# A change to a kernel

A Trainium2 kernel in Tile. Each change is traced through the code before it is run; then its result is given, and at the end why.

## The inputs

The reference program's inputs, by name, type and shape:

~~~text
L0_attn_x: float32 [16, 256, 128]
L0_attn_gamma: float32 [1, 1, 128]
L0_attn_beta: float32 [1, 1, 128]
L0_attn_w_qkv: float32 [128, 384]
L0_attn_w_out: float32 [128, 128]
L0_attn_b_out: float32 [128]
L0_ffn_gate_w: float32 [8, 128]
L0_ffn_w1: float32 [8, 128, 128]
L0_ffn_w2: float32 [8, 128, 128]
L0_ffn_w3: float32 [8, 128, 128]
L0_ffn_sw1: float32 [128, 128]
L0_ffn_sw2: float32 [128, 128]
L0_ffn_sw3: float32 [128, 128]
L0_ffn_expert_bias: float32 [8]
L1_attn_Wq: float32 [128, 1024]
L1_attn_Wk: float32 [128, 1024]
L1_attn_Wv: float32 [128, 1024]
L1_attn_Wo: float32 [1024, 128]
L1_attn_Kq: float32 [16, 64, 64]
L1_attn_Kk: float32 [16, 64, 64]
L1_ffn_Wqkv: float32 [6, 128, 3072]
L1_ffn_q_scale: float32 [6, 64]
L1_ffn_k_scale: float32 [6, 64]
L1_ffn_Wo: float32 [6, 1024, 128]
L1_ffn_ln_g: float32 [6, 128]
L1_ffn_ln_b: float32 [6, 128]
L1_ffn_W1: float32 [6, 128, 682]
L1_ffn_b1: float32 [6, 682]
L1_ffn_W2: float32 [6, 341, 128]
L1_ffn_b2: float32 [6, 128]
~~~

## The kernel

This version passes the check below. Parts that the changes do not touch are left out, as marked.

~~~python
import heapq
from contextlib import ExitStack
from functools import partial
from itertools import zip_longest
import concourse.bass as bass
import concourse.tile as tile
from concourse import mybir
from concourse._compat import with_exitstack
F32 = mybir.dt.float32
I32 = mybir.dt.int32
AF = mybir.ActivationFunctionType
ALU = mybir.AluOpType
AX = mybir.AxisListType
PSUM = bass.MemoryType.PSUM
P = 128
NSEQ = 16
SEQ = 256
TPS = SEQ // P
SPU = 2
NU = NSEQ // SPU
TPU = SPU * TPS
UT = SPU * SEQ
DEPTH = 6
HEADS = 16
DH = 64
WIN = 32
QB = 64
KB = QB + WIN
XW = WIN + SEQ + 1
NB = P // WIN
AHEAD = 3
NEXP = 8
INNER = HEADS * DH
DI = 341
FCH = [(0, 128), (128, 128), (256, 85)]
EPS = 1e-5
FEPS = 1e-12
class Buf:
    def __init__(self, kind):
        self.kind, self.left, self.t, self.slot = kind, 0, None, None
class Step:
    def __init__(self, eng, work, fn, after, takes, uses, rank, table, count):
        self.eng, self.work, self.fn, self.rank = eng, work, fn, rank
        self.count = count
        self.takes, self.uses, self.table = takes, uses, table
        self.next, self.wait = [], 0
        for b in (*takes, *uses):
            b.left += 1
        for s in after:
            s.next.append(self)
            self.wait += 1
class Plan:
    LAG = {"pe": 0.25, "act": 0.15, "dve": 0.12, "pool": 0.15, "sp": 2.0}
    SWITCH = 1.3
    BLOCK, SPAN = 256, 3.6
    def __init__(self, slots):
        self.slots, self.steps, self.tick = slots, [], 0
        self.free = {k: list(range(len(v))) for k, v in slots.items()}
    def step(self, eng, work, fn, after=(), takes=(), uses=(), rank=0, table=None, count=0):
        after = [a for a in after if a is not None]
        s = Step(eng, work, fn, after, takes, uses, rank, table, count)
        self.steps.append(s)
        return s
# ... lines 64 to 69 left out
        half, pair = self.free["half"], self.free["pair"]
# ... lines 71 to 79 left out
    def _give(self, b):
        if b.kind != "bank":
            self.free[b.kind].append(b.slot)
            return
        p, h = b.slot
        half = self.free["half"]
        if (p, 1 - h) in half:
            half.remove((p, 1 - h))
            self.free["pair"].append(p)
        else:
            half.append(b.slot)
    def run(self):
        self.free["half"] = []
        at = {}
        ready = {}
        events = []
        count = 0
# ... lines 97 to 177 left out
    def _dense(self, s, now, past, events):
        room = self.BLOCK - s.count
        for t, c in reversed(past):
            room -= c
            if room < 0:
                wait = t + self.SPAN - s.work
                if wait > now + 1e-6:
                    self.unique -= 1
                    heapq.heappush(events, (wait, self.unique, None))
                    return True
                return False
        return False
    def _fits(self, kinds, k):
        want = kinds.count(k)
        if k == "bank":
            return want <= len(self.free["half"]) + 2 * len(self.free["pair"])
        return want <= len(self.free[k])
class Part:
    pass
def interleave(parts):
    for _ in zip_longest(*parts):
        pass
@with_exitstack
def tile_kernel(ctx: ExitStack, tc: tile.TileContext, a: dict, out: bass.AP):
    nc = tc.nc
    pe, act, dve, pool, sp = nc.tensor, nc.scalar, nc.vector, nc.gpsimd, nc.sync
    const = ctx.enter_context(tc.tile_pool(name="const", bufs=1))
    res = ctx.enter_context(tc.tile_pool(name="res", bufs=1))
    small = ctx.enter_context(tc.tile_pool(name="small", bufs=4))
    def load(pl, shape, src, name, **kw):
        t = pl.tile(shape, F32, name=name, tag=name, **kw)
        sp.dma_start(out=t, in_=src)
        return t
    def load_bc(pl, n, src, name, **kw):
        t = pl.tile([P, n], F32, name=name, tag=name, **kw)
        sp.dma_start(out=t, in_=src.partition_broadcast(P))
        return t
    ident = load(const, [P, P], a["c_ident"], "ident")
    nhalf = const.tile([P, 1], F32, name="nhalf")
    pool.memset(nhalf, -0.5)
    ones_mean = const.tile([P, P], F32, name="ones_mean")
    pool.memset(ones_mean, 1.0 / P)
    def bc(ap, shape, axis):
        return ap.unsqueeze(axis).to_broadcast(shape)
    def rsqrt(o, i, n):
        pool.tensor_tensor(o, i, nhalf.to_broadcast([P, n]), ALU.pow)
    def layernorm(dst, src, n):
        st = small.tile([P, n, 6], F32, name="ln_st", tag=f"ln_st{n}")
        mv = small.tile([P, n, 2], F32, name="ln_mv", tag=f"ln_mv{n}")
        ve = small.tile([P, n], F32, name="ln_ve", tag=f"ln_ve{n}")
        rs = small.tile([P, n], F32, name="ln_rs", tag=f"ln_rs{n}")
# ... lines 229 to 233 left out
        for j in range(n):
# ... lines 235 to 237 left out
            )
    def transpose4(ps, src, n):
        for j in range(n):
            pe.transpose(ps[:, j * P : (j + 1) * P], src[:, j, :], ident)
    def unit_dram(t, u):
        return t[u * SPU : (u + 1) * SPU].rearrange("s (t p) d -> p (s t) d", p=P)
    dr = ctx.enter_context(tc.tile_pool(name="dr", bufs=1, space=bass.MemoryType.DRAM))
    keep = [dr.tile([P, UT], F32, name=f"keep{u}", tag=f"keep{u}") for u in range(NU)]
    xs = [
        res.tile([P, SPU, XW], F32, name=f"xs{u}", tag=f"xs{u}") for u in range(NU)
# ... lines 248 to 250 left out
    wp = ctx.enter_context(tc.tile_pool(name="wp", bufs=1))
    def load_attn_weights(wp, i):
        w = {}
        w["qkv"] = load(wp, [P, 3 * INNER], a["L1_ffn_Wqkv"][i], "d_wqkv")
        w["o"] = load(
            wp, [P, 8, P], a["L1_ffn_Wo"][i].rearrange("(c p) d -> p c d", p=P), "d_wo"
        )
        w["sc"] = load_bc(wp, 4 * DH, a["qk_scale"][i], "d_sc")
        return w
    def load_ffn_weights(wp, i):
        w = {}
        w["1"] = load(wp, [P, 2 * DI], a["L1_ffn_W1"][i], "d_w1")
        w["2"] = wp.tile([P, 3, P], F32, name="d_w2")
        sp.dma_start(
            out=w["2"][:, 0:2, :],
            in_=a["L1_ffn_W2"][i, 0:256].rearrange("(c p) d -> p c d", p=P),
        )
        sp.dma_start(out=w["2"][:85, 2, :], in_=a["L1_ffn_W2"][i, 256:DI])
        w["b"] = load(wp, [P, 9], a["d_bias"][i], "d_bias")
        return w
    abc = ctx.enter_context(ExitStack())
    xres = abc.enter_context(tc.tile_pool(name="xres", bufs=1))
    xu = [xres.tile([P, TPU, P], F32, name=f"xu{u}", tag=f"xu{u}") for u in range(NU)]
    with ExitStack() as st:
        wa = st.enter_context(tc.tile_pool(name="wa", bufs=1))
        sa = st.enter_context(tc.tile_pool(name="sa", bufs=2))
        pa = st.enter_context(tc.tile_pool(name="pa", bufs=8, space=PSUM))
        def ps():
            return pa.tile([P, 512], F32, name="pa_t", tag="pa")
        xin = []
        def load_x(u):
            t = sa.tile([P, TPU, P], F32, name="xin", bufs=3)
            sp.dma_start(out=t, in_=unit_dram(a["L0_attn_x"], u))
            xin.append(t)
# ... lines 285 to 288 left out
        wo = load(wa, [P, P], a["L0_attn_w_out"], "a_wo")
# ... lines 290 to 292 left out
        for u in range(NU):
# ... lines 294 to 296 left out
            xn = sa.tile([P, TPU, P], F32, name="a_xn")
# ... lines 298 to 300 left out
            xnT = sa.tile([P, UT], F32, name="a_xnT")
# ... lines 302 to 304 left out
            mk = small.tile([P, SPU], F32, name="a_mk")
# ... lines 306 to 308 left out
            ek = sa.tile([P, UT], F32, name="a_ek")
            sk = small.tile([P, SPU], F32, name="a_sk")
# ... lines 311 to 316 left out
            rk = small.tile([P, SPU], F32, name="a_rk")
# ... lines 318 to 320 left out
            qT = sa.tile([P, UT], F32, name="a_qT")
# ... lines 322 to 328 left out
            v4 = sa.tile([P, TPU, P], F32, name="a_v4")
# ... lines 330 to 332 left out
            ek4 = sa.tile([P, TPU, P], F32, name="a_ek4")
            act.copy(ek4.rearrange("p j d -> p (j d)"), pe_k)
            pc = ps()
            cx = sa.tile([P, SPU, P], F32, name="a_cx")
# ... lines 337 to 352 left out
            oT = sa.tile([P, UT], F32, name="a_oT")
# ... lines 354 to 360 left out
            y4 = sa.tile([P, TPU, P], F32, name="a_y4")
# ... lines 362 to 366 left out
    with ExitStack() as st:
        wb = st.enter_context(tc.tile_pool(name="wb", bufs=1))
        sb = st.enter_context(tc.tile_pool(name="sb", bufs=3))
        pb = st.enter_context(tc.tile_pool(name="pb", bufs=8, space=PSUM))
        NE1 = NEXP + 1
        def ps():
            return pb.tile([P, 512], F32, name="pb_t", tag="pb")
# ... lines 374 to 379 left out
        for u in range(NU):
# ... lines 381 to 383 left out
            xt = sb.tile([P, UT], F32, name="b_xT")
# ... lines 385 to 391 left out
            sc = sb.tile([P, TPU, NEXP], F32, name="b_sc")
# ... lines 393 to 395 left out
            bs = sb.tile([P, TPU, NEXP], F32, name="b_bs")
            dve.tensor_tensor(bs, sc, bc(eb, [P, TPU, NEXP], 1), ALU.add)
            sh = [P, TPU, NEXP, NEXP]
            gt = sb.tile(sh, F32, name="b_gt")
            eq = sb.tile(sh, F32, name="b_eq")
# ... lines 401 to 405 left out
            rank = sb.tile([P, TPU, NEXP], F32, name="b_rank")
            dve.tensor_reduce(rank, gt, AX.X, ALU.add)
            s1 = sb.tile([P, TPU, NE1], F32, name="b_s1")
# ... lines 409 to 412 left out
            s2 = sb.tile([P, TPU, NE1], F32, name="b_s2")
            dve.tensor_tensor(s2, s1, s1, ALU.mult)
            r4 = sb.tile([P, TPU, P], F32, name="b_r4")
            for j in range(TPU):
                py = ps()
                xj = xt[:, j * P : (j + 1) * P]
                for g in range(3):
# ... lines 420 to 427 left out
                    h = sb.tile([P, 3, P], F32, name="b_h")
# ... lines 429 to 442 left out
                    hT = sb.tile([P, 3 * P], F32, name="b_hT")
# ... lines 444 to 452 left out
    with ExitStack() as st:
        wc = st.enter_context(tc.tile_pool(name="wc", bufs=1))
        wf = {}
        for nm in ("q", "k"):
            wf[nm] = wc.tile([P, INNER], F32, name=f"c_wf{nm}", tag=f"c_wf{nm}")
        with ExitStack() as pre:
            sp_ = pre.enter_context(tc.tile_pool(name="c_pre", bufs=1))
            pp_ = pre.enter_context(tc.tile_pool(name="c_pps", bufs=2, space=PSUM))
            for nm in ("q", "k"):
                wT = load(sp_, [P, 8, P], a[f"c_w{nm}T"], f"c_w{nm}T")
                kb = sp_.tile([P, 8, P], F32, name=f"c_kb{nm}", tag=f"c_kb{nm}")
# ... lines 464 to 467 left out
                for hf in range(2):
                    pw = pp_.tile([P, 512], F32, name="c_pw")
# ... lines 470 to 475 left out
        wv = load(wc, [P, INNER], a["L1_attn_Wv"], "c_wv")
        wo = load(
            wc, [P, 8, P], a["L1_attn_Wo"].rearrange("(c p) d -> p c d", p=P), "c_wo"
        )
        tri = load(wc, [P, 3 * P], a["c_tri"], "c_tri")
        sc_ = st.enter_context(tc.tile_pool(name="sc", bufs=2))
        pf_ = st.enter_context(tc.tile_pool(name="pf", bufs=2, space=PSUM))
        pt_ = st.enter_context(tc.tile_pool(name="pt", bufs=2, space=PSUM))
        po_ = st.enter_context(tc.tile_pool(name="po", bufs=1, space=PSUM))
        def ps2():
            return pf_.tile([P, 1024], F32, name="pf_t", tag="pf")
        def ps1():
            return pt_.tile([P, 512], F32, name="pt_t", tag="pt")
        def features(q):
            q.va = sc_.tile([P, TPS, HEADS, DH + 1], F32, name="c_va")
# ... lines 491 to 493 left out
            for t in range(TPS):
# ... lines 495 to 500 left out
                for nm in ("q", "k"):
# ... lines 502 to 506 left out
                    mx = sc_.tile([P, HEADS], F32, name="c_mx")
                    mn = sc_.tile([P, HEADS], F32, name="c_mn")
                    dve.tensor_reduce(mx, f3, AX.X, ALU.max)
                    dve.tensor_reduce(mn, f3, AX.X, ALU.min)
                    e = sc_.tile([P, HEADS, 2, DH], F32, name="c_e")
# ... lines 512 to 515 left out
                    sm = sc_.tile([P, 2 * HEADS], F32, name="c_sm")
# ... lines 517 to 520 left out
                    for g in range(4):
                        if t == 0:
                            q.fT[nm, g] = sc_.tile(
# ... lines 524 to 536 left out
        def combine(q):
            y = sc_.tile([P, TPS, HEADS, DH], F32, name="c_y", bufs=1)
            for g in range(4):
                po = po_.tile([P, 2, 512], F32, name="c_po")
                for k in range(4):
# ... lines 542 to 549 left out
                    A = sc_.tile([P, 3 * P], F32, name="c_A", bufs=3)
# ... lines 551 to 565 left out
                z = sc_.tile([P, TPS, 4], F32, name="c_z")
# ... lines 567 to 573 left out
            for t in range(TPS):
                j = q.s * TPS + t
                yT = sc_.tile([P, 8, P], F32, name="c_yT")
# ... lines 577 to 604 left out
        before = None
        for u in range(NU):
            px = ps1()
            transpose4(px, xu[u], TPU)
            xt = sc_.tile([P, UT], F32, name="c_xT")
            act.copy(xt, px)
            r4 = sc_.tile([P, TPU, P], F32, name="c_r4")
# ... lines 612 to 618 left out
    with ExitStack() as st:
        wps = [wp, st.enter_context(tc.tile_pool(name="wp2", bufs=1))]
        wps = [wp, st.enter_context(tc.tile_pool(name="wp2", bufs=1))]
        cd = st.enter_context(tc.tile_pool(name="cd", bufs=1))
        sd = st.enter_context(tc.tile_pool(name="sd", bufs=4))
        pp = st.enter_context(tc.tile_pool(name="pp", bufs=1, space=PSUM))
        def several(pl, n, shape, name):
            return [pl.tile(shape, F32, name=f"{name}{k}", tag=f"{name}{k}") for k in range(n)]
        win = cd.tile([P, TPS, 2 * WIN], F32, name="d_win")
# ... lines 628 to 633 left out
        slots = {
# ... lines 635 to 637 left out
            "va": several(cd, 2, [P, NB, 8, DH + 1], "d_va"),
# ... lines 639 to 643 left out
            "y": several(cd, 2, [P, 8, 2, DH], "d_y"),
            "oT": several(cd, 2, [P, 8, SEQ], "d_oT"),
# ... lines 646 to 651 left out
        for va in slots["va"]:
            pool.memset(va[:, :, :, DH : DH + 1], 1.0)
        plan = Plan(slots)
        step = plan.step
        def heads(ap):
            return ap.rearrange("p (h d) -> p h d", d=DH)
        def swapped(ap):
            return ap.rearrange("p (h x d) -> p h x d", x=2, d=DH // 2)[:, :, ::-1, :]
        def inv_norm(x, n):
            dve.tensor_scalar(x, x, 1e-24, None, ALU.max)
            y = sd.tile([P, n], F32, name="d_ny")
            t = sd.tile([P, n], F32, name="d_nt")
            dve.tensor_scalar(
                y.bitcast(I32), x.bitcast(I32), -0.5, 1597463007.0, ALU.mult, ALU.add
            )
            for _ in range(3):
                dve.tensor_tensor(t, y, y, ALU.mult)
                dve.scalar_tensor_tensor(t, t, -0.5, x, ALU.mult, ALU.mult)
                dve.scalar_tensor_tensor(y, t, 1.5, y, ALU.add, ALU.mult)
            return y
        def projections(q, t):
# ... lines 673 to 675 left out
            t1s, adds, reds = [], [], []
            def product(qk, pj):
                for hf in range(2):
                    c = qk * INNER + hf * 512
                    pe.matmul(
                        pj.t[:, hf * 512 : (hf + 1) * 512], lhsT=xj,
                        rhs=q.w["qkv"][:, c : c + 512], start=True, stop=True,
                    )
            def first(qk, pj, t1):
                cc = slice(qk * DH, (qk + 1) * DH)
                dve.tensor_tensor(
                    t1.t, heads(pj.t), bc(q.lay.tab[:, 0, t, cc], hs, 1), ALU.mult
                )
            def second(qk, pj, t2):
                cc = slice(qk * DH, (qk + 1) * DH)
                h4 = [P, HEADS, 2, DH // 2]
                dve.tensor_tensor(
                    t2.t.rearrange("p h (x d) -> p h x d", x=2), swapped(pj.t),
                    bc(q.lay.tab[:, 1, t, cc].rearrange("p (x d) -> p x d", x=2), h4, 1),
                    ALU.mult,
                )
            def squares(qk, sq):
                if qk == 0:
                    o.ss = sd.tile([P, 2, HEADS], F32, name="d_ss")
                dve.tensor_reduce(o.ss[:, qk, :], sq.t, AX.X, ALU.add)
            def norms():
                o.rn = inv_norm(o.ss.rearrange("p g h -> p (g h)"), 2 * HEADS)
            def scale(qk, t1):
                pool.tensor_tensor(
                    t1.t, t1.t, bc(o.rn[:, qk * HEADS : (qk + 1) * HEADS], hs, 2), ALU.mult
                )
            def turn(t1, pz):
                for c in range(8):
                    pe.transpose(
                        pz.t[:, c * P : (c + 1) * P],
                        t1.t[:, 2 * c : 2 * c + 2, :].rearrange("p h d -> p (h d)"), ident,
                    )
            def put(dst, off, pz):
                act.copy(
                    dst.t[:, :, off : off + P], pz.t.rearrange("p (c n) -> p c n", n=P)
                )
            for qk in range(2):
                pj, sq, t1, t2 = Buf("pair"), Buf("sq"), Buf("t1"), Buf("t2")
                mm = step(
                    "pe", 1.76, partial(product, qk, pj), [*q.ready, *q.loaded, q.gate(t)],
                    [pj], rank=rank, count=8,
# ... lines 722 to 727 left out
                a1 = step("dve", 1.14, partial(first, qk, pj, t1), [mm, q.tabbed], [t1], [pj], rank)
# ... lines 729 to 758 left out
        def attention(q, t):
# ... lines 760 to 762 left out
            pS, e, va, eT, y = Buf("pair"), Buf("e"), Buf("va"), Buf("eT"), Buf("y")
            def scores(g):
                for c in (2 * g, 2 * g + 1):
                    for par in range(2):
                        r = slice(par * DH, (par + 1) * DH)
                        s0 = par * 512 + c * 2 * WIN
                        for b in range(NB):
                            k0 = t * P + b * WIN
                            pe.matmul(
                                pS.t[b * WIN : (b + 1) * WIN, s0 : s0 + 2 * WIN],
                                lhsT=qT.t[r, c, b * WIN : (b + 1) * WIN],
                                rhs=kT.t[r, c, k0 : k0 + 2 * WIN],
                                start=True, stop=True,
                            )
            def mask():
                s3 = pS.t.rearrange("p (h k) -> p h k", k=2 * WIN)
                dve.tensor_tensor(s3, s3, bc(win[:, t, :], [P, HEADS, 2 * WIN], 1), ALU.add)
            def top():
                o.m = sd.tile([P, HEADS], F32, name="d_m")
                dve.tensor_reduce(
                    o.m, pS.t.rearrange("p (h k) -> p h k", k=2 * WIN), AX.X, ALU.max
                )
            def below():
                dve.tensor_tensor(
                    e.t.rearrange("p c a k -> p a c k"),
                    pS.t.rearrange("p (a c k) -> p a c k", a=2, k=2 * WIN),
                    bc(o.m.rearrange("p (a c) -> p a c", a=2), [P, 2, 8, 2 * WIN], 3),
                    ALU.subtract,
                )
            def exps():
                ef = e.t.rearrange("p c a k -> p (c a k)")
                act.activation(ef, ef, AF.Exp)
            def values(b2, pv):
                wv = q.w["qkv"][:, 2 * INNER :].rearrange("p (c a d) -> p a c d", a=2, d=DH)
                for j in range(2):
                    x0 = t * P + (2 * b2 + j) * WIN
                    for par in range(2):
                        pe.matmul(
                            pv.t[par * DH : (par + 1) * DH, j * 512 : (j + 1) * 512],
                            lhsT=q.x[:, x0 : x0 + 2 * WIN], rhs=wv[:, par, :, :],
                            start=True, stop=True,
                        )
            def put_values(b2, pv):
                act.copy(
                    va.t[:, 2 * b2 : 2 * b2 + 2, :, 0:DH],
                    pv.t.rearrange("p (j c d) -> p j c d", j=2, d=DH),
                )
            def turn(src, pz):
                for c in range(8):
                    pe.transpose(
                        pz.t[:, c * P : (c + 1) * P],
                        src.t[:, c, :, :].rearrange("p a k -> p (a k)"), ident,
                    )
            def mix(hh, g, po):
                for k in (2 * g, 2 * g + 1):
                    c = 4 * hh + k
                    for par in range(2):
                        r = slice(par * DH, (par + 1) * DH)
                        s0 = par * 512 + k * (DH + 1)
                        for b in range(NB):
                            pe.matmul(
                                po.t[b * WIN : (b + 1) * WIN, s0 : s0 + DH + 1],
                                lhsT=eT.t[r, c, b * WIN : (b + 1) * WIN],
                                rhs=va.t[r, b, c, :], start=True, stop=True,
                            )
            def divide(hh, po):
                o4 = po.t.rearrange("p (a n) -> p a n", a=2)[:, :, : 4 * (DH + 1)].rearrange(
                    "p a (k d) -> p a k d", d=DH + 1
                )
                z = sd.tile([P, 2, 4], F32, name="d_z")
                dve.reciprocal(z, o4[:, :, :, DH])
                dve.tensor_tensor(
                    y.t[:, 4 * hh : 4 * hh + 4, :, :].rearrange("p k a d -> p a k d"),
                    o4[:, :, :, 0:DH], bc(z, [P, 2, 4, DH], 3), ALU.mult,
                )
            def put_out(pz):
                act.copy(
                    q.oT.t[:, :, t * P : (t + 1) * P],
                    pz.t.rearrange("p (c n) -> p c n", n=P),
                )
# ... lines 843 to 850 left out
            mk = step("dve", 1.15, mask, sc, [], [pS], rank)
            tp = step("dve", 1.15, top, [mk], [], [pS], rank)
            be = step("dve", 1.15, below, [tp], [e], [pS], rank)
            ex = step("act", 0.98, exps, [be], [], [e], rank, ("exp", 0))
            q.soft.append(be)
            vs = []
            for b2 in range(NB // 2):
                pv = Buf("pair")
                v = step(
                    "pe", 1.94, partial(values, b2, pv), [*q.ready, *q.loaded, sc[-1]], [pv], [], rank, count=16,
                )
                vs.append(
                    step(
                        "act", 0.97, partial(put_values, b2, pv), [v],
                        [] if b2 else [va], [pv] + ([va] if b2 else []), rank,
                    )
                )
            pz = Buf("pair")
            te = step("pe", 0.88, partial(turn, e, pz), [ex], [pz], [e], rank, count=16)
# ... lines 870 to 873 left out
            ds = []
            for hh in range(2):
                po = Buf("pair")
                mx = []
                for g in range(2):
                    mx.append(
                        step(
                            "pe", 0.38, partial(mix, hh, g, po), [pe_, *vs, *mx], [] if g else [po],
                            [eT, va] + ([po] if g else []), rank, count=64,
                        )
                    )
                ds.append(
                    step(
                        "dve", 0.85, partial(divide, hh, po), mx,
                        [] if hh else [y], [po] + ([y] if hh else []), rank,
                    )
                )
            py = Buf("pair")
            ty = step("pe", 0.88, partial(turn, y, py), ds, [py], [y], rank, count=16)
            if t == 0:
                q.oT = Buf("oT")
            q.outs.append(
                step(
                    "act", 0.97, partial(put_out, py), [ty],
                    [] if t else [q.oT], [py] + ([q.oT] if t else []), rank,
                )
            )
        def output(q):
            pr = Buf("bank")
            def product():
                for c in range(8):
                    pe.matmul(
                        pr.t[:, :SEQ], lhsT=q.w["o"][:, c, :], rhs=q.oT.t[:, c, :],
                        start=(c == 0), stop=(c == 7),
                    )
            def add():
                for h2 in range(2):
                    hp = slice(h2 * DH, (h2 + 1) * DH)
                    xo = q.x[hp, WIN + h2 : WIN + h2 + SEQ]
                    dve.tensor_tensor(xo, pr.t[hp, :SEQ], xo, ALU.add)
            rank = q.rank + 1
            mm = step("pe", 3.5, product, [*q.outs, *q.loaded], [pr], [q.oT], rank, count=32)
            return step("dve", 0.9, add, [mm], [], [pr], rank)
        def feed_forward(u, w, after, loaded, rank):
# ... lines 918 to 921 left out
            o = Part()
            def turn():
                for s in range(SPU):
                    for t in range(TPS):
                        j = s * TPS + t
                        pe.transpose(
                            px.t[:, j * P : (j + 1) * P],
                            x[:, s, WIN + t * P : WIN + (t + 1) * P], ident,
                        )
            def stats():
                o.mv = sd.tile([P, TPU, 2], F32, name="f_mv")
                stt = sd.tile([P, TPU, 6], F32, name="f_st")
                o.ve = sd.tile([P, TPU], F32, name="f_ve")
                for j in range(TPU):
                    dve.bn_stats(stt[:, j, :], px.t[:, j * P : (j + 1) * P])
                for j in range(TPU):
                    dve.bn_aggr(o.mv[:, j, :], stt[:, j, :])
                dve.tensor_scalar(o.ve, o.mv[:, :, 1], EPS, None, ALU.add)
            def root():
                o.rs = sd.tile([P, TPU], F32, name="f_rs")
                rsqrt(o.rs, o.ve, TPU)
            def centre():
                for j in range(TPU):
                    dve.tensor_scalar(
                        xc.t[:, j, :], px.t[:, j * P : (j + 1) * P], o.mv[:, j, 0:1],
                        o.rs[:, j : j + 1], ALU.subtract, ALU.mult,
                    )
            def affine():
                act.activation(
                    xn.t, pn.t, AF.Identity, bias=w["b"][:, 7:8], scale=w["b"][:, 6:7]
                )
            def inner(g, c, pj):
                c0, n = FCH[c]
                pe.matmul(
                    pj.t[:n, :], lhsT=w["1"][:, g * DI + c0 : g * DI + c0 + n], rhs=xn.t,
                    start=True, stop=True,
                )
            def gelu(c, pj, h):
                n = FCH[c][1]
                act.activation(
                    h.t[:n, :], pj.t[:n, :], AF.Gelu, bias=w["b"][:n, 3 + c : 4 + c]
                )
            def gated(c, pj, h):
                n = FCH[c][1]
                dve.scalar_tensor_tensor(
                    h.t[:n, :], pj.t[:n, :], w["b"][:n, c : c + 1], h.t[:n, :],
                    ALU.add, ALU.mult,
                )
            def outer(hb):
                for c, (_, n) in enumerate(FCH):
                    pe.matmul(
                        po.t, lhsT=w["2"][:n, c, :], rhs=hb[c].t[:n, :],
                        start=(c == 0), stop=(c == 2),
                    )
            def add():
                for h2 in range(2):
                    hp = slice(h2 * DH, (h2 + 1) * DH)
                    xo = x[hp, :, WIN + h2 : WIN + h2 + SEQ]
                    dve.scalar_tensor_tensor(
                        xo, po.t[hp, :].rearrange("p (s n) -> p s n", s=SPU),
                        w["b"][hp, 8:9], xo, ALU.add, ALU.add,
                    )
# ... lines 984 to 1007 left out
        def make_tables(q, w):
            tab = cd.tile([P, 2, TPS, 2 * DH], F32, name="d_tab", bufs=2)
            for k in range(2):
                dve.tensor_tensor(
                    tab[:, k, :, :], rope[:, k, :, :],
                    bc(w["sc"][:, k * 2 * DH : (k + 1) * 2 * DH], [P, TPS, 2 * DH], 1),
                    ALU.mult,
                )
            q.tab = tab
        class Seq(Part):
            def gate(self, t):
                k = 2 * self.n + t - AHEAD
                return every[k // 2].soft[k % 2] if k >= 0 else None
        every, ffn, last = [], [[None] * NU for _ in range(DEPTH)], {}
        for i in range(DEPTH):
            lay = Part()
            def fetch_a(i=i, lay=lay):
                lay.w.update(load_attn_weights(wps[i % 2], i))
            def fetch_f(i=i, lay=lay):
                lay.wff.update(load_ffn_weights(wps[i % 2], i))
            lay.w, lay.wff = {}, {}
            base = i * NSEQ * TPS
            la = step("sp", 9.0, fetch_a, [last.get(("a", i - 2))], rank=base)
            lf = step("sp", 4.0, fetch_f, [last.get(("f", i - 2))], rank=base)
            lb = step("dve", 0.8, partial(make_tables, lay, lay.w), [la], rank=base)
            for u in range(NU):
                adds = []
                for s in range(SPU):
# ... lines 1036 to 1042 left out
                    q.turned, q.tiles, q.soft, q.outs = [], [], [], []
# ... lines 1044 to 1047 left out
                    for t in range(TPS):
# ... lines 1049 to 1053 left out
        with tc.manual_schedule():
            plan.run()
        def half(kind, u, h):
            b = slots[kind][u % 2]
            b = b.rearrange("p c a d -> p (c a d)") if len(b.shape) == 4 else b.rearrange("p h d -> p (h d)")
            return b[:, h * UT : (h + 1) * UT]
        for u in range(NU):
            xk, o4 = half("y", u, 0), half("y", u, 1).rearrange("p (j d) -> p j d", d=P)
# ... lines 1062 to 1077 left out
def _constants(np):
# ... lines 1079 to 1088 left out
    first = band & ((np.arange(P)[:, None] >= QB) | (k >= WIN))
    win = np.where(np.stack([first, band], axis=1), 0.0, -3.0e38)
    c["c_win"] = np.tile(win[:, :, None, :], (1, 1, 4, 1)).reshape(P, TPS, 4 * KB)
    f = np.float32
    half = np.arange(0, DH, 2, dtype=f)
# ... lines 1094 to 1097 left out
    base = ((half + f(0.4 * DH)) / f(1.4 * DH)).astype(f).astype(np.float64)
# ... lines 1099 to 1102 left out
    qk = 8.0
# ... lines 1104 to 1112 left out
_PLAIN = [
# ... lines 1114 to 1126 left out
    sc = np.stack([i["L1_ffn_q_scale"], i["L1_ffn_k_scale"]], axis=1)
# ... lines 1128 to 1137 left out
def kernel(**inputs):
# ... lines 1139 to 1143 left out
    args = {
        n: nc.dram_tensor(n, v.shape, mybir.dt.from_np(v.dtype), kind="ExternalInput").ap()
        for n, v in arrays.items()
    }
    out = nc.dram_tensor("out_0", (NSEQ, SEQ, P), F32, kind="ExternalOutput").ap()
# ... lines 1149 to 1153 left out
~~~

## The check

Each version is built for the chip and then run in the instruction-level simulator with its race detector on. The run must end, and the outputs must be finite and agree with the reference within bounds. A version can fail by a data race, a semaphore race, a deadlock, NaN or inf, wrong values, a read of memory that it has not written, or a refusal by the build. The simulator fills memory that was never written with NaN and refuses most reads of bytes that still belong to an earlier tile. Tile gives a tile its slot at its first write; tiles of one tag take their slots in the order in which the code first writes them, while other ready work may be reordered; a deadlock over slots is found when the kernel is built. The race detector takes semaphore waits and drains, with what follows from them, as order. Queue order serves between TensorE's matmuls and transposes, except in the row-tile case below; on another engine it does not order a compute instruction's write after an earlier compute instruction's read, whatever the distance. It also counts as data races, when nothing orders them, two engines on one PSUM bank and 32-partition quadrant, reads included; two matmuls from different row tiles of one tiling mode into one bank and quadrant; and two Pool instructions in which different Q7 cores both read or both write the same 16 partitions, the cores being counted from each operand's start partition. A wait on an engine's compute instruction covers its earlier compute instructions. Most reads of SBUF or PSUM bytes last written under another tensor's name are refused, padding included.

## Change 1, to the kernel above

~~~diff
--- before.py
+++ after.py
@@ -251,10 +251,9 @@
     wp = ctx.enter_context(tc.tile_pool(name="wp", bufs=1))
     def load_attn_weights(wp, i):
         w = {}
-        w["qkv"] = load(wp, [P, 3 * INNER], a["L1_ffn_Wqkv"][i], "d_wqkv")
-        w["o"] = load(
-            wp, [P, 8, P], a["L1_ffn_Wo"][i].rearrange("(c p) d -> p c d", p=P), "d_wo"
-        )
+        w["qkv"] = wp.tile([P, 2 * INNER], F32, name="d_wqkv", tag="d_wqkv")
+        sp.dma_start(out=w["qkv"], in_=a["L1_ffn_Wqkv"][i][:, : 2 * INNER])
+        w["vo"] = wp.tile([P, HEADS, P], F32, name="d_wvo", tag="d_wvo")
         w["sc"] = load_bc(wp, 4 * DH, a["qk_scale"][i], "d_sc")
         return w
     def load_ffn_weights(wp, i):
@@ -620,7 +619,7 @@
         wps = [wp, st.enter_context(tc.tile_pool(name="wp2", bufs=1))]
         wps = [wp, st.enter_context(tc.tile_pool(name="wp2", bufs=1))]
         cd = st.enter_context(tc.tile_pool(name="cd", bufs=1))
-        sd = st.enter_context(tc.tile_pool(name="sd", bufs=4))
+        sd = st.enter_context(tc.tile_pool(name="sd", bufs=3))
         pp = st.enter_context(tc.tile_pool(name="pp", bufs=1, space=PSUM))
         def several(pl, n, shape, name):
             return [pl.tile(shape, F32, name=f"{name}{k}", tag=f"{name}{k}") for k in range(n)]
@@ -635,22 +634,20 @@
             "pair": several(pp, 4, [P, 1024], "pp"),
             "kT": several(cd, 2, [P, 8, WIN + SEQ], "d_kT"),
             "qT": several(cd, 3, [P, 8, P], "d_qT"),
-            "va": several(cd, 2, [P, NB, 8, DH + 1], "d_va"),
+            "xw": several(cd, 2, [P, TPS * NB, P], "d_xw"),
             "sq": several(cd, 2, hs, "d_sq"),
             "t1": several(cd, 4, hs, "d_t1"),
             "t2": several(cd, 2, hs, "d_t2"),
             "e": several(cd, 2, [P, 8, 2, 2 * WIN], "d_e"),
             "eT": several(cd, 2, [P, 8, P], "d_eT"),
-            "y": several(cd, 2, [P, 8, 2, DH], "d_y"),
-            "oT": several(cd, 2, [P, 8, SEQ], "d_oT"),
+            "zT": several(cd, 2, [P, 2, 8, SEQ], "d_zT"),
+            "wj": several(cd, 1, [P, 3, 512], "d_wj"),
             "xc": several(cd, 1, [P, TPU, P], "f_xc"),
             "xn": several(cd, 1, [P, UT], "f_xn"),
             "h": several(cd, 4, [P, UT], "f_h"),
         }
         for kT in slots["kT"]:
             pool.memset(kT[:, :, 0:WIN], 0.0)
-        for va in slots["va"]:
-            pool.memset(va[:, :, :, DH : DH + 1], 1.0)
         plan = Plan(slots)
         step = plan.step
         def heads(ap):
@@ -718,14 +715,14 @@
                 pj, sq, t1, t2 = Buf("pair"), Buf("sq"), Buf("t1"), Buf("t2")
                 mm = step(
                     "pe", 1.76, partial(product, qk, pj), [*q.ready, *q.loaded, q.gate(t)],
-                    [pj], rank=rank, count=8,
+                    [pj, t1], rank=rank, count=8,
                 )
                 s = step(
                     "act", 0.97,
                     lambda sq=sq, pj=pj: act.activation(sq.t, heads(pj.t), AF.Square),
                     [mm], [sq], [pj], rank,
                 )
-                a1 = step("dve", 1.14, partial(first, qk, pj, t1), [mm, q.tabbed], [t1], [pj], rank)
+                a1 = step("dve", 1.14, partial(first, qk, pj, t1), [mm, q.tabbed], [], [pj, t1], rank)
                 a2 = step("dve", 1.14, partial(second, qk, pj, t2), [mm, q.tabbed], [t2], [pj], rank)
                 reds.append(step("dve", 1.14, partial(squares, qk, sq), [s, *reds], [], [sq], rank))
                 adds.append(
@@ -756,11 +753,36 @@
             q.turned.append(o.done[1])
             o.qT = qT
             q.tiles.append(o)
+        def windows(q):
+            pz, rank = Buf("pair"), q.rank
+            def spread():
+                x = q.x
+                src = bass.AP(x.tensor, x.offset, [x.ap[0], [WIN, TPS * NB], [0, 2], [1, 2 * WIN]])
+                act.copy(
+                    xd.t.rearrange("p h d -> p (h d)").rearrange(
+                        "p (b a k) -> p b a k", a=2, k=2 * WIN
+                    ),
+                    src,
+                )
+            def turn():
+                for b in range(TPS * NB):
+                    pe.transpose(
+                        pz.t[:, b * P : (b + 1) * P],
+                        xd.t.rearrange("p h d -> p (h d)")[:, b * P : (b + 1) * P], ident,
+                    )
+            xd, q.xw = Buf("sq"), Buf("xw")
+            begun = every[q.n - 1].soft[0] if q.n else None
+            dp = step("act", 0.97, spread, [*q.ready, begun], [xd, q.xw, pz], [], rank)
+            tn = step("pe", 0.88, turn, [dp], [], [xd, pz], rank, count=16)
+            q.spread = step(
+                "act", 0.97,
+                lambda: act.copy(q.xw.t.rearrange("p b d -> p (b d)"), pz.t), [tn], [], [pz, q.xw], rank,
+            )
         def attention(q, t):
             rank = q.rank + t
             o = q.tiles[t]
             qT, kT = o.qT, q.kT
-            pS, e, va, eT, y = Buf("pair"), Buf("e"), Buf("va"), Buf("eT"), Buf("y")
+            pS, e, eT = Buf("pair"), Buf("e"), Buf("eT")
             def scores(g):
                 for c in (2 * g, 2 * g + 1):
                     for par in range(2):
@@ -775,70 +797,49 @@
                                 start=True, stop=True,
                             )
             def mask():
-                s3 = pS.t.rearrange("p (h k) -> p h k", k=2 * WIN)
-                dve.tensor_tensor(s3, s3, bc(win[:, t, :], [P, HEADS, 2 * WIN], 1), ALU.add)
-            def top():
-                o.m = sd.tile([P, HEADS], F32, name="d_m")
-                dve.tensor_reduce(
-                    o.m, pS.t.rearrange("p (h k) -> p h k", k=2 * WIN), AX.X, ALU.max
-                )
-            def below():
                 dve.tensor_tensor(
                     e.t.rearrange("p c a k -> p a c k"),
                     pS.t.rearrange("p (a c k) -> p a c k", a=2, k=2 * WIN),
-                    bc(o.m.rearrange("p (a c) -> p a c", a=2), [P, 2, 8, 2 * WIN], 3),
-                    ALU.subtract,
-                )
+                    win[:, t, :].unsqueeze(1).unsqueeze(1).to_broadcast([P, 2, 8, 2 * WIN]),
+                    ALU.add,
+                )
+            def each():
+                return e.t.rearrange("p c a k -> p (c a) k")
+            es = [P, HEADS, 2 * WIN]
+            def top():
+                o.m = sd.tile([P, HEADS], F32, name="d_m")
+                dve.tensor_reduce(o.m, each(), AX.X, ALU.max)
+            def below():
+                pool.tensor_tensor(each(), each(), bc(o.m, es, 2), ALU.subtract)
             def exps():
                 ef = e.t.rearrange("p c a k -> p (c a k)")
                 act.activation(ef, ef, AF.Exp)
-            def values(b2, pv):
-                wv = q.w["qkv"][:, 2 * INNER :].rearrange("p (c a d) -> p a c d", a=2, d=DH)
-                for j in range(2):
-                    x0 = t * P + (2 * b2 + j) * WIN
-                    for par in range(2):
-                        pe.matmul(
-                            pv.t[par * DH : (par + 1) * DH, j * 512 : (j + 1) * 512],
-                            lhsT=q.x[:, x0 : x0 + 2 * WIN], rhs=wv[:, par, :, :],
-                            start=True, stop=True,
-                        )
-            def put_values(b2, pv):
-                act.copy(
-                    va.t[:, 2 * b2 : 2 * b2 + 2, :, 0:DH],
-                    pv.t.rearrange("p (j c d) -> p j c d", j=2, d=DH),
-                )
-            def turn(src, pz):
+            def total():
+                o.z = sd.tile([P, HEADS], F32, name="d_z")
+                dve.tensor_reduce(o.z, each(), AX.X, ALU.add)
+                dve.reciprocal(o.z, o.z)
+            def divide():
+                pool.tensor_tensor(each(), each(), bc(o.z, es, 2), ALU.mult)
+            def turn(pz):
                 for c in range(8):
                     pe.transpose(
                         pz.t[:, c * P : (c + 1) * P],
-                        src.t[:, c, :, :].rearrange("p a k -> p (a k)"), ident,
-                    )
-            def mix(hh, g, po):
-                for k in (2 * g, 2 * g + 1):
-                    c = 4 * hh + k
-                    for par in range(2):
-                        r = slice(par * DH, (par + 1) * DH)
-                        s0 = par * 512 + k * (DH + 1)
-                        for b in range(NB):
-                            pe.matmul(
-                                po.t[b * WIN : (b + 1) * WIN, s0 : s0 + DH + 1],
-                                lhsT=eT.t[r, c, b * WIN : (b + 1) * WIN],
-                                rhs=va.t[r, b, c, :], start=True, stop=True,
-                            )
-            def divide(hh, po):
-                o4 = po.t.rearrange("p (a n) -> p a n", a=2)[:, :, : 4 * (DH + 1)].rearrange(
-                    "p a (k d) -> p a k d", d=DH + 1
-                )
-                z = sd.tile([P, 2, 4], F32, name="d_z")
-                dve.reciprocal(z, o4[:, :, :, DH])
-                dve.tensor_tensor(
-                    y.t[:, 4 * hh : 4 * hh + 4, :, :].rearrange("p k a d -> p a k d"),
-                    o4[:, :, :, 0:DH], bc(z, [P, 2, 4, DH], 3), ALU.mult,
-                )
-            def put_out(pz):
+                        e.t[:, c, :, :].rearrange("p a k -> p (a k)"), ident,
+                    )
+            def mix(par, pz):
+                r = slice(par * DH, (par + 1) * DH)
+                for b in range(NB):
+                    pe.matmul(
+                        pz.t[:, b * 8 * WIN : (b + 1) * 8 * WIN],
+                        lhsT=q.xw.t[r, t * NB + b, :],
+                        rhs=eT.t[r, :, b * WIN : (b + 1) * WIN], start=True, stop=True,
+                    )
+            def put(par, pz):
                 act.copy(
-                    q.oT.t[:, :, t * P : (t + 1) * P],
-                    pz.t.rearrange("p (c n) -> p c n", n=P),
+                    q.zT.t[:, par, :, t * P : (t + 1) * P].rearrange(
+                        "p c (b n) -> p b c n", n=WIN
+                    ),
+                    pz.t.rearrange("p (b c n) -> p b c n", b=NB, n=WIN),
                 )
             sc = []
             for g in range(4):
@@ -848,63 +849,40 @@
                         [] if g else [pS], [qT, kT] + ([pS] if g else []), rank, count=64,
                     )
                 )
-            mk = step("dve", 1.15, mask, sc, [], [pS], rank)
-            tp = step("dve", 1.15, top, [mk], [], [pS], rank)
-            be = step("dve", 1.15, below, [tp], [e], [pS], rank)
-            ex = step("act", 0.98, exps, [be], [], [e], rank, ("exp", 0))
-            q.soft.append(be)
-            vs = []
-            for b2 in range(NB // 2):
-                pv = Buf("pair")
-                v = step(
-                    "pe", 1.94, partial(values, b2, pv), [*q.ready, *q.loaded, sc[-1]], [pv], [], rank, count=16,
-                )
-                vs.append(
-                    step(
-                        "act", 0.97, partial(put_values, b2, pv), [v],
-                        [] if b2 else [va], [pv] + ([va] if b2 else []), rank,
-                    )
-                )
+            mk = step("dve", 1.15, mask, sc, [e], [pS], rank)
+            tp = step("dve", 1.15, top, [mk], [], [e], rank)
+            be = step("pool", 1.95, below, [tp], [], [e], rank)
+            ex = step("act", 1.0, exps, [be], [], [e], rank, ("exp", 0))
+            q.soft.append(tp)
+            sm = step("dve", 1.35, total, [ex], [], [e], rank)
+            dv = step("pool", 1.95, divide, [sm], [], [e], rank)
             pz = Buf("pair")
-            te = step("pe", 0.88, partial(turn, e, pz), [ex], [pz], [e], rank, count=16)
+            te = step("pe", 0.88, partial(turn, pz), [dv], [pz], [e], rank, count=16)
             pe_ = step(
                 "act", 0.97,
                 lambda: act.copy(eT.t.rearrange("p c n -> p (c n)"), pz.t), [te], [eT], [pz], rank,
             )
-            ds = []
-            for hh in range(2):
-                po = Buf("pair")
-                mx = []
-                for g in range(2):
-                    mx.append(
-                        step(
-                            "pe", 0.38, partial(mix, hh, g, po), [pe_, *vs, *mx], [] if g else [po],
-                            [eT, va] + ([po] if g else []), rank, count=64,
-                        )
-                    )
-                ds.append(
-                    step(
-                        "dve", 0.85, partial(divide, hh, po), mx,
-                        [] if hh else [y], [po] + ([y] if hh else []), rank,
-                    )
-                )
-            py = Buf("pair")
-            ty = step("pe", 0.88, partial(turn, y, py), ds, [py], [y], rank, count=16)
             if t == 0:
-                q.oT = Buf("oT")
-            q.outs.append(
-                step(
-                    "act", 0.97, partial(put_out, py), [ty],
-                    [] if t else [q.oT], [py] + ([q.oT] if t else []), rank,
-                )
-            )
+                q.zT = Buf("zT")
+            for par in range(2):
+                pz2 = Buf("pair")
+                new = [q.zT] if t == 0 and par == 0 else []
+                mx = step(
+                    "pe", 0.95, partial(mix, par, pz2), [pe_, q.spread, *q.mixed[:1]], [pz2, *new],
+                    [eT, q.xw] + ([] if new else [q.zT]), rank, count=16,
+                )
+                q.mixed.append(mx)
+                q.outs.append(
+                    step("act", 0.97, partial(put, par, pz2), [mx], [], [pz2, q.zT], rank)
+                )
         def output(q):
             pr = Buf("bank")
             def product():
-                for c in range(8):
+                for h in range(HEADS):
+                    c, par = divmod(h, 2)
                     pe.matmul(
-                        pr.t[:, :SEQ], lhsT=q.w["o"][:, c, :], rhs=q.oT.t[:, c, :],
-                        start=(c == 0), stop=(c == 7),
+                        pr.t[:, :SEQ], lhsT=q.w["vo"][:, h, :], rhs=q.zT.t[:, par, c, :],
+                        start=(h == 0), stop=(h == HEADS - 1),
                     )
             def add():
                 for h2 in range(2):
@@ -912,8 +890,43 @@
                     xo = q.x[hp, WIN + h2 : WIN + h2 + SEQ]
                     dve.tensor_tensor(xo, pr.t[hp, :SEQ], xo, ALU.add)
             rank = q.rank + 1
-            mm = step("pe", 3.5, product, [*q.outs, *q.loaded], [pr], [q.oT], rank, count=32)
+            mm = step("pe", 6.9, product, [*q.outs, *q.lay.joined], [pr], [q.zT], rank, count=64)
             return step("dve", 0.9, add, [mm], [], [pr], rank)
+        def join(i, lay, after, rank):
+            wv = a["L1_ffn_Wqkv"][i][:, 2 * INNER :]
+            wo = a["L1_ffn_Wo"][i].rearrange("(c p) d -> p c d", p=P)
+            def fetch(g, b):
+                sp.dma_start(out=b.t[:, 0, :], in_=wv[:, g * 512 : (g + 1) * 512])
+                sp.dma_start(
+                    out=b.t[:, 1, :].rearrange("p (c d) -> p c d", d=P),
+                    in_=wo[:, 4 * g : 4 * g + 4, :],
+                )
+            def turn(b, pz):
+                for c in range(4):
+                    pe.transpose(
+                        pz.t[:, c * P : (c + 1) * P], b.t[:, 0, c * P : (c + 1) * P], ident
+                    )
+            def product(b, pz):
+                for h in range(8):
+                    c, par = divmod(h, 2)
+                    r = slice(par * DH, (par + 1) * DH)
+                    pe.matmul(
+                        pz.t[:, h * P : (h + 1) * P], lhsT=b.t[r, 2, c * P : (c + 1) * P],
+                        rhs=b.t[r, 1, c * P : (c + 1) * P], start=True, stop=True,
+                    )
+            def put(g, pz):
+                act.copy(
+                    lay.w["vo"][:, 8 * g : 8 * g + 8, :].rearrange("p h d -> p (h d)"), pz.t
+                )
+            for g in range(2):
+                b, pz, pt = Buf("wj"), Buf("pair"), Buf("bank")
+                ld = step("sp", 2.0, partial(fetch, g, b), after, [b], [], rank)
+                tn = step("pe", 0.45, partial(turn, b, pt), [ld], [pt], [b], rank, count=8)
+                cp = step(
+                    "act", 0.55, lambda b=b, pt=pt: act.copy(b.t[:, 2, :], pt.t), [tn], [], [b, pt], rank
+                )
+                pm = step("pe", 1.0, partial(product, b, pz), [cp], [pz], [b], rank, count=32)
+                lay.joined.append(step("act", 0.97, partial(put, g, pz), [pm], [], [pz], rank))
         def feed_forward(u, w, after, loaded, rank):
             x = xs[u]
             px, pn, po = Buf("bank"), Buf("bank"), Buf("bank")
@@ -1025,11 +1038,14 @@
                 lay.w.update(load_attn_weights(wps[i % 2], i))
             def fetch_f(i=i, lay=lay):
                 lay.wff.update(load_ffn_weights(wps[i % 2], i))
-            lay.w, lay.wff = {}, {}
+            lay.w, lay.wff, lay.joined = {}, {}, []
             base = i * NSEQ * TPS
+            early = max(base - NSEQ * TPS // 2, 0)
+            begun = every[early // TPS].soft[0] if i else None
             la = step("sp", 9.0, fetch_a, [last.get(("a", i - 2))], rank=base)
             lf = step("sp", 4.0, fetch_f, [last.get(("f", i - 2))], rank=base)
             lb = step("dve", 0.8, partial(make_tables, lay, lay.w), [la], rank=base)
+            join(i, lay, [la, begun], early)
             for u in range(NU):
                 adds = []
                 for s in range(SPU):
@@ -1040,11 +1056,12 @@
                     q.x = xs[u][:, s, :]
                     q.ready = [ffn[i - 1][u]] if i else []
                     q.loaded, q.tabbed = [la], lb
-                    q.turned, q.tiles, q.soft, q.outs = [], [], [], []
+                    q.turned, q.tiles, q.soft, q.mixed, q.outs = [], [], [], [], []
                     every.append(q)
                     q.w = lay.w
                     for t in range(TPS):
                         projections(q, t)
+                    windows(q)
                     for t in range(TPS):
                         attention(q, t)
                     adds.append(output(q))
@@ -1058,7 +1075,7 @@
             b = b.rearrange("p c a d -> p (c a d)") if len(b.shape) == 4 else b.rearrange("p h d -> p (h d)")
             return b[:, h * UT : (h + 1) * UT]
         for u in range(NU):
-            xk, o4 = half("y", u, 0), half("y", u, 1).rearrange("p (j d) -> p j d", d=P)
+            xk, o4 = half("t2", u, 0), half("t2", u, 1).rearrange("p (j d) -> p j d", d=P)
             xf, r4 = half("t1", u, 0), half("t1", u, 1).rearrange("p (j d) -> p j d", d=P)
             px = slots["pair"][u % 4][:, :UT]
             sp.dma_start(out=xk, in_=keep[u])
~~~

### Trace

1. Hunks in order.
- `load_attn_weights`: `d_wqkv` shrinks to [P, 2048]. `d_wo` goes. `d_wvo` [P, 16, 128] is new and has no DMA.
- `sd` goes from 4 to 3 bufs.
- `slots`: `va`, `y` and `oT` go. `xw` (2 × [P, 8, 128]), `zT` (2 × [P, 2, 8, 256]) and `wj` (1 × [P, 3, 512]) come in. The `va` memset goes.
- `projections`: `t1` is taken at `mm` instead of `a1`.
- `windows` is new: an ACT copy from a hand-built AP into an `sq` slot, 8 transposes into a PSUM pair, and a copy to `xw`.
- `attention`: `mask` writes `e`. `below` and `divide` run on Pool. `total` is new. `mix` and `put` work per parity, each with its own pair.
- `output`: 16 accumulating matmuls with `vo` and `zT`.
- `join` is new: two DMAs into `wj`, 4 transposes into a bank, 8 matmuls into a pair, and a copy into `vo`.
- Layer loop: calls to `join` and `windows`. The tail uses `t2` slots in place of `y`.

2. SBUF per partition, changed items only.
- Weights per pool, before: 12288 + 4096 = 16384 B. After: 8192 + 8192 = 16384 B, unchanged.
- `cd` removed: `va` 2 × 4·8·65·4 = 16640, `y` 2 × 4096 = 8192, `oT` 2 × 8192 = 16384, in all 41216 B.
- `cd` added: `xw` 8192, `zT` 2 × 16384 = 32768, `wj` 6144, in all 47104 B.
- Growth is 5888 B, less the small saving in `sd`. The full total needs lines that are left out, so it cannot be formed.

3. Is the `spread` source in bounds? It is `[x.ap[0], [WIN, 8], [0, 2], [1, 64]]` on `q.x`, whose row has XW = 289 elements. At b=0 it reads columns 0..63, at b=4 columns 128..191, at b=7 columns 224..287. The old `values` read `x0 : x0 + 64` with x0 = t·128 + b·32, which gives the same windows and the same maximum of 287. Dim 0 is unchanged and every later step is shorter than a row. The destination holds 8·2·64 = 1024 elements, which fills an `sq` slot. Column 287 is below 289, so the read stays inside the row.

4. `windows.turn` transposes [128, 128] blocks into `pz.t[:, b*P:(b+1)*P]`. Blocks 0..3 land in the first bank and 4..7 in the second. All of them read partitions 0..127, so there is one tile position. Result rows 0..63 and 64..127 both hold the window's 64 keys, because of the step-0 dim. That gives each parity its keys at its own partitions.

5. The softmax chain. `mask` reads one PSUM input plus `win` and writes `e` with heads ordered (c a). `top` reduces `each()` in the same (c a) order, so `o.m` matches `below`. Pool's `below` and `divide` touch `e`, `o.m` and `o.z`, all in SBUF starting at partition 0. No Pool operand is in PSUM, and each core keeps its own 16 partitions. A masked entry is -3e38 minus a small maximum, which is finite, and its exp is 0. The sum is at least 1, so the reciprocal is finite.

6. Does `mix` cross row tiles within a bank? `mix(par, pz)` uses `r = slice(par*DH, (par+1)*DH)` for all four b. Columns are b·256..(b+1)·256, so b=0,1 go to bank 0 and b=2,3 to bank 1. Each `par` takes a fresh `pz2 = Buf("pair")`. One pair therefore receives one row tile per step. When a slot is reused, the ACT `put` read lies between the two writes, and the next writer waits on it. `pz2 = Buf("pair")` inside the `par` loop closes this one.

7. `output.product`: head h = 2c + par reads `vo[:, h, :]` and `zT[:, par, c, :]`, with K = 128 and `start=(h == 0)`. `zT` is filled for both t and both par by `q.outs`. `vo` is written only by `join.put`, and `mm` is placed after `q.lay.joined`. For g=0 `put` covers heads 0..7 and for g=1 heads 8..15, so all of `vo` is written before the first read. Mathematically `vo[h]` = Wv_h · Wo_h, and h = 8g + 2c + par agrees with the row blocks `wo[:, 4g:4g+4, :]`.

8. `join.product`, row tile and bank per matmul. The lines are `r = slice(par * DH, (par + 1) * DH)`, `lhsT=b.t[r, 2, ...]`, `rhs=b.t[r, 1, ...]`, and output `pz.t[:, h * P : (h + 1) * P]`. The Trainium skill, page "TensorE: Matmul & The Clock Gate", states that the row of the tile position follows the partition where the operands start in SBUF. A bank holds 512 fp32 columns.
- h=0: par 0, rows 0..63, columns 0..127, bank 0.
- h=1: par 1, rows 64..127, columns 128..255, bank 0.
- h=2: par 0, columns 256..383, bank 0.
- h=3: par 1, columns 384..511, bank 0.
- h=4..7: columns 512..1023, bank 1, alternating in the same way.

Every matmul has K = 64 and M = 128, so all share one tiling mode and write all four quadrants.

9. Does anything separate h=0 from h=1? They are neighbours on the PE queue within one `fn`, with no instruction of another engine between them. Both depend on `cp` and the DMA, which are met before h=0 starts. The Trainium skill, page "PSUM — Partial Sum Buffer", states that different row tiles must not access one bank at the same time. It adds that two such TensorE writes of one tiling mode into one bank and quadrant raise the collision. Tile gives these two TensorE instructions queue order only, and the check does not accept queue order across row tiles of one tiling mode in one bank and quadrant. By contrast, `scores` sends parity to separate banks through `s0 = par * 512 + ...`. `join.product` has no such offset. The pair h=0, h=1 is a counted race, first at layer 0, g=0, and again in every `join` step.

10. Planner slots. `windows` takes `xd`, `q.xw` and `pz` at once, after `every[q.n-1].soft[0]`. `xw` has 2 slots, released after a sequence's four `mix` steps. `zT` is taken by the first `mix`, and the other three follow `q.mixed[:1]`. It is released by `output`, which needs `joined`. `join` needs a bank, a pair and the single `wj` slot. A stall is conceivable if all pairs are held behind `zT`, but `run` and `_place` are left out, so no cycle is shown.

11. The tail reads `half("t2", u, ·)`, a [P, 16, 64] slot of 1024 elements. `sp.dma_start(out=xk, ...)` writes half 0 first. The writers of `o4` are left out.

12. Weighing. The row-tile collision in `join.product` is certain on every schedule and is met early in layer 0. A build refusal for 5.9 KB more SBUF, or a planner stall, would come sooner, but neither follows from the printed lines. The arithmetic checks out. The forecast is a data race on the first PSUM bank of `join`'s pair, between the h=0 and h=1 matmuls.

Verdict before the run: it fails with a data race (chance of passing: 4 in 100).

### Result

The version failed with a data race.

~~~text
PsumBankConflict: PSUM bank conflict (core 0): PE WRITE(pp2_9557) and the earlier PE WRITE(pp2_9557) both use PSUM bank 4, partitions 0-31, and nothing orders them: the earlier instruction is PE instruction #4133 and engine PE is only synchronized with PE instructions through #4132. PSUM collision: two Tensor Engine matmuls from different row tiles (stationary operands at SBUF partitions 0 and 64, tiling mode 64x128) write the same PSUM bank quadrant (partitions 0-127 and 0-127) without ordering. The PE array runs different row tiles of one tiling mode concurrently; on trn2 this is NRT error 1004 (PSUM_COLLISION) at 4 or more fp32 columns per matmul and silently wrong sums at 1-2 columns.
Prior Instruction I-9648 :  PE Matmult wait:S[Activation_49]>=642 out=[dt.float32@pp2_9557_set:[[1024, 128], [1, 128]]] in=[dt.float32@d_wj0_9580_set+512:[[1536, 64], [1, 128]], dt.float32@d_wj0_9580_set+1024:[[1536, 64], [1, 128]]] start_tensor_calc=True stop_tensor_calc=True tile_size=(64, 128) tile_position=(0, 0) 
Current Instruction I-9649 :  PE Matmult out=[dt.float32@pp2_9557_set+128:[[1024, 128], [1, 128]]] in=[dt.float32@d_wj0_9580_set+98816:[[1536, 64], [1, 128]], dt.float32@d_wj0_9580_set+99328:[[1536, 64], [1, 128]]] start_tensor_calc=True stop_tensor_calc=True tile_size=(64, 128) tile_position=(64, 0) 
~~~

## Trying a fix

Steps 8 and 9 found this fault: PE #4133 (I-9649, `tile_position=(64, 0)`, +128) is `h=1` of `join`'s `product`, I-9648 (`tile_position=(0, 0)`) is `h=0`, both in bank 4 of `pp2_9557`. A repair must give each parity its own bank and let `put` restore head order.

~~~diff
--- before.py
+++ after.py
@@ -912,10 +912,14 @@
                     r = slice(par * DH, (par + 1) * DH)
                     pe.matmul(
-                        pz.t[:, h * P : (h + 1) * P], lhsT=b.t[r, 2, c * P : (c + 1) * P],
+                        pz.t[:, par * 512 + c * P : par * 512 + (c + 1) * P],
+                        lhsT=b.t[r, 2, c * P : (c + 1) * P],
                         rhs=b.t[r, 1, c * P : (c + 1) * P], start=True, stop=True,
                     )
             def put(g, pz):
                 act.copy(
-                    lay.w["vo"][:, 8 * g : 8 * g + 8, :].rearrange("p h d -> p (h d)"), pz.t
+                    lay.w["vo"][:, 8 * g : 8 * g + 8, :].rearrange(
+                        "p (c a) d -> p a c d", a=2
+                    ),
+                    pz.t.rearrange("p (a c d) -> p a c d", a=2, d=P),
                 )
             for g in range(2):
~~~

Row tile 0 now fills columns 0 to 511, one bank, and row tile 64 fills 512 to 1023, the next. `put` sends block (a, c) to head 2c + a, so `vo` keeps its order. Counts, space and slots stay the same, and `put` keeps three free dimensions. The remaining risk is a second fault later in the run, in `mix`, the weight reuse or the tail, whose lines are partly left out; the printed arithmetic shows none. Chance of passing: 80 in 100.

The patched version passed the check.

The run confirms that the race is gone and hid no other; no chip ran the patched version. Separate banks cure the fault without added order and give up nothing of the change. Three corrections: separate banks are one repair and not the only one, since a wait between the matmuls of the two row tiles would also serve; "the earlier instruction is PE instruction #4133" is I-9648 (h=0), not I-9649; and `put` did not keep three free dimensions: `"p h d -> p (h d)"` had one, the patched copy has three. `mix` needed no mending.

## Why change 1 failed

The deciding rule is in the message and in the Trainium skill, page "PSUM — Partial Sum Buffer": different row tiles of one tiling mode must not write one bank and quadrant unordered; in the message's pair neither disjoint columns nor queue order serves. Before the change `w["o"]` came by DMA with no matmul, and `scores` and the old `mix` split parities by `par * 512`.

A chip would be harmed (not run): at 128 fp32 columns per matmul, page and message agree on error 1004.

The trace in hindsight. The forecast before the first run was right, and steps 8 and 9 decided it. Recounted, 41216 B removed, 47104 B added, 5888 B growth and the last `spread` column 287 hold. The result settles the doubts of steps 2 and 10: the kernel was built and ran as far as `join`, so there was no space refusal and no stall before it, and the patched version then ran to the end. Steps 2, 10 and 11 stopped at left-out lines; step 3 took `xd` as 1024 elements with `hs` unprinted. The pass of the patched version, which leaves `mix` and `zT` as they were, bears out steps 6 and 7: the heads stay in order once `put` stores block (a, c) as head 2c + a.

To carry over. When matmuls take their operands from different row tiles, such as partitions 0..63 and 64..127, list the tiling mode, the output bank and the quadrants of each matmul, and check that two row tiles of one tiling mode never write one bank and quadrant with only queue order between them.
